# A change to a kernel

A Trainium2 kernel in raw Bass. Each change is traced through the code before it is run; then its result is given, and at the end why.

## The inputs

From the reference program:

~~~python
kernel_name = 'mk_xattn_seq_d1_seqx_r4_2646a0'
~~~

The reference program's inputs, by name, type and shape:

~~~text
x: float32 [2, 1024, 256]
ctx_1024: float32 [2, 77, 256]
L0_xattn_sa_wq: float32 [256, 256]
L0_xattn_sa_bq: float32 [256]
L0_xattn_sa_wk: float32 [256, 256]
L0_xattn_sa_bk: float32 [256]
L0_xattn_sa_wv: float32 [256, 256]
L0_xattn_sa_bv: float32 [256]
L0_xattn_sa_wo: float32 [256, 256]
L0_xattn_sa_bo: float32 [256]
L0_xattn_ca_wq: float32 [256, 256]
L0_xattn_ca_bq: float32 [256]
L0_xattn_ca_wk: float32 [256, 256]
L0_xattn_ca_bk: float32 [256]
L0_xattn_ca_wv: float32 [256, 256]
L0_xattn_ca_bv: float32 [256]
L0_xattn_ca_wo: float32 [256, 256]
L0_xattn_ca_bo: float32 [256]
L0_xattn_ln1_g: float32 [256]
L0_xattn_ln1_b: float32 [256]
L0_xattn_ln2_g: float32 [256]
L0_xattn_ln2_b: float32 [256]
L0_xattn_ln3_g: float32 [256]
L0_xattn_ln3_b: float32 [256]
L0_xattn_router_w: float32 [256, 8]
L0_xattn_router_b: float32 [8]
L0_xattn_e_w1: float32 [8, 256, 1024]
L0_xattn_e_b1: float32 [8, 1024]
L0_xattn_e_w2: float32 [8, 1024, 256]
L0_xattn_e_b2: float32 [8, 256]
~~~

## The kernel

This version passes the check below. Parts that the changes do not touch are left out, as marked.

~~~python
from contextlib import ExitStack
import concourse.bass as bass
from concourse import mybir
P = 128
B, S, D = 2, 1024, 256
SE = 77
H, HD = 16, 16
E, FF = 8, 1024
EPS = 1e-5
KC = D // P
FC = FF // P
T = B * S
NT = T // P
TB = S // P
HH = P // HD
QUAD = 4
QG = 512
NG = S // QG
BANK = 512
VW = 2 * HD
Q_PART = (0, 0, 1, 1, 0, 2)
K_PART = (0, 1, 0, 1, 2, 0)
NGR = len(Q_PART)
R_S = NGR * HD
R_M = R_S + 3
NEG = -1e30
NSLOT = (2 * T + E * (P - 1)) // P
NPARAM = 10
MORE = 11776
class Mark:
    def __init__(self, sem, value):
        self.sem, self.value = sem, value
class Engine:
    def __init__(self, sem):
        self.sem, self.count, self.queue, self.waited = sem, 0, [], {}
    def wait(self, *marks):
        for m in marks:
            if m is not None and self.waited.get(id(m.sem), 0) < m.value:
                self.waited[id(m.sem)] = m.value
                self.queue.append((lambda e, m=m: e.wait_ge(m.sem, m.value), None, 0))
    def do(self, call, *after):
        self.wait(*after)
        self.queue.append((call, None, 0))
    def mark(self, call, *after):
        self.wait(*after)
        self.count += 1
        self.queue.append((call, self.sem, 1))
        return Mark(self.sem, self.count)
    def dma(self, call, stream, *after):
        self.wait(*after)
        stream.count += 16
        self.queue.append((call, stream.sem, 16))
        return Mark(stream.sem, stream.count)
    def run(self, e):
        for call, sem, inc in self.queue:
            made = call(e)
            if sem is not None:
                made.then_inc(sem, inc)
class Stream:
    def __init__(self, sem):
        self.sem, self.count = sem, 0
class Ring:
    def __init__(self, buffers):
        self.buffers, self.free, self.at = buffers, [()] * len(buffers), -1
    def next(self):
        self.at = (self.at + 1) % len(self.buffers)
        free, self.free[self.at] = self.free[self.at], None
        assert free is not None, "a buffer is taken again before it was given back"
# ... lines 69 to 79 stand in the diff
        step()
def build(nc, x, ctx_in, par, wts, router_w, w1, b1, w2, b2, out):
    f32, bf16, i32, u32 = mybir.dt.float32, mybir.dt.bfloat16, mybir.dt.int32, mybir.dt.uint32
    ALU, ACT, AX = mybir.AluOpType, mybir.ActivationFunctionType, mybir.AxisListType
    stack = ExitStack()
    with stack:
        def sb(name, shape, dt=f32):
            return stack.enter_context(nc.sbuf_tensor(name, shape, dt))
        n_sem = [0]
        def stream(name):
            n_sem[0] += 1
            return Stream(stack.enter_context(nc.semaphore(f"dma_{name}_{n_sem[0]}")))
        PE, ACTE, DVE, POOL, SP = (Engine(stack.enter_context(nc.semaphore(f"done_{n}")))
                                   for n in ("pe", "act", "dve", "pool", "sp"))
        parts_d = nc.dram_tensor("parts_scratch", [2 * B * (H // HH), 2, 3, P, S], bf16, kind="Internal").ap()
        negm_d = nc.dram_tensor("negmax_scratch", [2 * B * (H // HH), 3, HH, S], bf16, kind="Internal").ap()
# ... lines 96 to 98 left out
        param = sb("param_rows", [P, NPARAM, D])
        ident = sb("ident", [P, P])
        identb = sb("identb", [P, P], bf16)
        mask_qk = sb("mask_qk", [P, P], bf16)
        b_qk = sb("b_qk", [P, 2, 2, KC])
# ... lines 104 to 107 left out
        mv = sb("mean_var", [P, NT, 2])
        rstd = sb("rstd", [P, NT])
        sdev = sb("sdev", [P, NT])
        pm = sb("part_max", [P, TB, HH, 2])
        negm = sb("neg_max", [P, TB, HH])
        negp = sb("neg_max_parts", [P, TB, 3, HH], bf16)
        negr = sb("neg_max_rest", [P, TB, HH])
        rsum = sb("recip_sum", [P, 2, QUAD, QUAD])
        (A_BV, A_BO, C_BV, C_BO, G1, B1N, G2, B2N, G3, B3N) = range(NPARAM)
        W_WORDS = 2 * E * KC * FF
        arena = sb("arena", [P, W_WORDS])
        more = sb("arena_more", [P, MORE])
        at = {"arena": 0, "more": 0}
        def cut(where, words):
            a = at[where]
            at[where] += words
            whole = arena if where == "arena" else more
            assert at[where] <= whole.shape[1], (where, at[where])
            return whole[:, a:a + words]
        def cut_bf(where, n):
            return cut(where, n // 2).bitcast(bf16)
        w1_sb = arena[:, 0:W_WORDS // 2]
        w2_sb = arena[:, W_WORDS // 2:W_WORDS]
        EW = KC * FF
        ka = [cut_bf("arena", HH * S).rearrange("p (h t) -> p h t", h=HH) for _ in range(2)]
# ... lines 133 to 149 stand in the diff
        at["more"] = 0
        slot_x = [cut("more", D) for _ in range(3)]
        slot_xT = [cut("more", D).rearrange("p (c n) -> p c n", c=KC) for _ in range(2)]
        bias12 = [cut("more", FF + D) for _ in range(3)]
        hid = [cut("more", FF) for _ in range(2)]
# ... lines 155 to 161 stand in the diff
        banks = Ring(work)
        pairs = Ring(st2)
        o_free = [()]
        s_x = [stream("x") for _ in range(B)]
        x_in = [SP.dma(lambda e, b=b: e.dma_start(res[:, b * TB:(b + 1) * TB, :],
                                                  x[b].rearrange("(t p) n -> p t n", p=P)), s_x[b])
                for b in range(B)]
        s_w = stream("w_self")
        for i in range(4):
            w_in = ACTE.dma(lambda e, i=i: e.dma_start(w_self[i], wts[i].rearrange("(c p) n -> p c n", p=P)), s_w)
        s_bc = stream("bias_cols")
        for a in range(2):
            for i in range(2):
                bc_in = SP.dma(lambda e, a=a, i=i: e.dma_start(
# ... lines 176 to 178 left out
        for i, row in enumerate(par["rows"]):
            par_in = SP.dma(lambda e, i=i, row=row: e.dma_start(
                param[:, i, :], row.rearrange("(o n) -> o n", o=1).to_broadcast([P, D])), s_pr)
        par_in = SP.dma(lambda e: e.dma_start(
            rbias[:, :], par["rb"].rearrange("(o n) -> o n", o=1).to_broadcast([P, E])), s_pr)
        s_wc = stream("w_cross")
        for i in range(4):
            wc_in = ACTE.dma(lambda e, i=i: e.dma_start(w_cross[i], wts[4 + i].rearrange("(c p) n -> p c n", p=P)), s_wc)
        wc_in = ACTE.dma(lambda e: e.dma_start(rw[:, :, :], router_w.rearrange("(c p) n -> p c n", p=P)), s_wc)
        wc_in = ACTE.dma(lambda e: e.dma_start(ctxn[0:SE, :, :], ctx_in.rearrange("b s n -> s b n")), s_wc)
# ... lines 189 to 196 left out
        idb_ok = DVE.mark(lambda e: e.tensor_copy(identb[:, :], ident[:, :]), id_ok)
# ... lines 198 to 209 left out
        x_t_free = [()]
        def transpose_tile(t, ready, dst, free, evac):
            i, bank, bfree = banks.next()
            PE.wait(ready, id_ok, *bfree)
# ... lines 214 to 216 left out
            src = bank[:, 0:D].rearrange("p (c n) -> p c n", c=KC)
            if evac is ACTE:
                done = ACTE.mark(lambda e: e.copy(dst, src), m, *free)
            else:
                done = DVE.mark(lambda e: e.tensor_copy(dst, src), m, *free)
            banks.release(i, done)
            return done
        def x_t_steps(b, ready, say):
            def step(t):
                say[t] = transpose_tile(b * TB + t, ready[t], xT[:, :, t * P:(t + 1) * P],
                                        x_t_free[0], ACTE if t % 2 else DVE)
# ... lines 228 to 234 stand in the diff
                self.n, self.cross, self.b, self.hh, self.slot = n, cross, b, hh, n % 2
# ... lines 236 to 242 stand in the diff
                if n0 == 0:
                    box["f"] = f_ring.next()
                fi, f, ffree = box["f"]
                w = min(BANK, n_tok - n0)
                i, bank, bfree = banks.next()
                PE.wait(w_ok, *bfree)
                for m in src_ok(n0, w):
                    PE.wait(m)
                for c in range(KC):
                    m = (PE.mark if c == KC - 1 else PE.do)(lambda e, c=c: e.matmul(
                        bank[:, 0:w], weights[:, c, st.hh * P:(st.hh + 1) * P], src(c, n0, w),
# ... lines 254 to 271 stand in the diff
                for k in range(3):
# ... lines 273 to 278 stand in the diff
                for g in range(NGR):
# ... lines 280 to 290 stand in the diff
                i, bank, bfree = banks.next()
                nk = 1 if st.cross else 4
                rows = SE if st.cross else P
                PE.wait(w_ok, *bfree)
                for k in range(nk):
                    for mk in src_ok((k0 + k) * P, rows):
                        PE.wait(mk)
                    for c in range(KC):
                        m = (PE.mark if k == nk - 1 and c == KC - 1 else PE.do)(lambda e, k=k, c=c: e.matmul(
                            bank[0:rows, k * P:(k + 1) * P], src(c, (k0 + k) * P, rows),
                            weights[:, c, st.hh * P:(st.hh + 1) * P], start=(c == 0), stop=(c == KC - 1)))
                if not st.cross:
                    x_t_free[0] = x_t_free[0] + (m,)
                bias = param[0:rows, row, st.hh * P:(st.hh + 1) * P].rearrange("p (h d) -> p h d", h=HH)
                key = "vac" if st.cross else "va"
                DVE.wait(m, par_in, *slot_free[key][st.slot])
                for k in range(nk):
                    to = vac[st.slot][0:rows, :, 0:HD] if st.cross else va[st.slot][:, k0 + k, :, 0:HD]
                    frm = bank[0:rows, k * P:(k + 1) * P].rearrange("p (h d) -> p h d", h=HH)
                    d = DVE.mark(lambda e, to=to, frm=frm: e.tensor_tensor(to, frm, bias, ALU.add))
                banks.release(i, d)
                st.va_ok = (d, const_ok)
            return [lambda k0=k0: make(k0) for k0 in range(0, 1 if st.cross else TB, 4)]
        def max_steps(st):
            box = {}
            def item(qb, c, w, h0, nh, diagonal):
                i, bank, bfree = banks.next()
                PE.wait(*st.q_ok, *st.k_ok, *bfree, mask_ok, idb_ok)
                for j in range(nh):
                    h = h0 + j
                    m = (PE.mark if j == nh - 1 and not diagonal else PE.do)(lambda e, h=h, j=j: e.matmul(
                        bank[:, j * w:(j + 1) * w], st.qa[0:R_S, h, qb * P:(qb + 1) * P],
                        st.ka[0:R_S, h, c * BANK:c * BANK + w], start=True, stop=not diagonal))
                    if diagonal:
                        m = (PE.mark if j == nh - 1 else PE.do)(lambda e, j=j: e.matmul(
                            bank[:, (j + 1) * w - P:(j + 1) * w], identb[:, :], mask_qk[:, :],
# ... lines 327 to 367 stand in the diff
                    continue
                keys = (qb + 1) * P
                for c in range((keys + BANK - 1) // BANK):
                    w = min(BANK, keys - c * BANK)
                    nh = BANK // w
# ... lines 373 to 382 stand in the diff
            nkb = lambda g: 1 if st.cross else (g + 1) * (QG // P)
            def score(g, quad, kb, pair):
                rows = SE if st.cross else P
# ... lines 386 to 392 stand in the diff
                    k0 = 0 if st.cross else kb * P
                    m = (PE.mark if j == 1 and not diagonal else PE.do)(lambda e, h=h, j=j, k0=k0: e.matmul(
                        ps[0:rows, j, 0:w], st.ka[0:R_M, h, k0:k0 + rows],
                        st.qa[0:R_M, h, g * QG + skip:(g + 1) * QG], start=True, stop=not diagonal))
                    if diagonal:
                        m = (PE.mark if j == 1 else PE.do)(lambda e, j=j: e.matmul(
                            ps[:, j, 0:P], mask_qk[:, :], identb[:, :], start=False, stop=True))
                pi, prob, pfree = pt_ring.next()
# ... lines 401 to 406 stand in the diff
                PE.wait(*st.va_ok, *(o_free[0] if first else ()))
                for pair in range(2):
                    pi, prob, x_ok, rows, skip, w = pending.pop(0)
                    PE.wait(x_ok)
                    for j in range(2):
                        c = pair * 2 + j
                        h = quad * QUAD + c
                        v = vac[st.slot][0:rows, h, :] if st.cross else va[st.slot][:, kb, h, :]
# ... lines 415 to 418 left out
            def normalise(g, quad):
                oi, o, ofree = ot_ring.next()
                if (g + quad) % 2:
                    cp = ACTE.mark(lambda e: e.copy(o, o_ps[:, :]), box["pv"], *ofree)
                else:
                    cp = DVE.mark(lambda e: e.tensor_copy(o, o_ps[:, :]), box["pv"], *ofree)
                o_free[0] = (cp,)
                box[g, quad] = (oi, o, cp)
            def divide(g, quad):
                oi, o, cp = box[g, quad]
                i, bank, bfree = banks.next()
                PE.wait(cp, *bfree)
# ... lines 431 to 438 left out
                DVE.wait(r, *onat_free[st.b])
# ... lines 440 to 464 left out
        def norm_stats(t, src, ready, k):
            m = DVE.mark(lambda e: e.bn_stats(stat[:, k, :], src), ready, *stat_free[k])
            m = DVE.mark(lambda e: e.bn_aggr(mv[:, t, :], stat[:, k, :]), m)
            stat_free[k] = (m,)
            return m
        def norm_scale(t0, n, ready):
            m = ACTE.mark(lambda e: e.activation(sdev[:, t0:t0 + n], mv[:, t0:t0 + n, 1], ACT.Sqrt,
                                                 bias=epsc[:, 0:1]), ready, const_ok)
            return DVE.mark(lambda e: e.reciprocal(rstd[:, t0:t0 + n], sdev[:, t0:t0 + n]), m)
# ... lines 474 to 483 stand in the diff
                tt = b * TB + t
                m_b = POOL.mark(lambda e: e.tensor_tensor(res[:, tt, :], res[:, tt, :], param[:, bo, :], ALU.add),
                                par_in, *x_t_src_free[b])
                i, bank, bfree = banks.next()
                PE.wait(onat_ok[b], *bfree)
                for c in range(KC):
                    m = (PE.mark if c == KC - 1 else PE.do)(lambda e, c=c: e.transpose(
                        bank[:, c * P:(c + 1) * P], onat[b][:, t, c * P:(c + 1) * P], ident[:, :]))
                onat_free[b] = (m,)
                oi, o, ofree = onT_ring.next()
                cp = ACTE.mark(lambda e: e.copy(o, bank[:, 0:D].rearrange("p (c n) -> p c n", c=KC)), m, *ofree)
                banks.release(i, cp)
                i, bank2, bfree = banks.next()
                PE.wait(cp, w_ok, *bfree)
# ... lines 498 to 501 left out
                s = DVE.mark(lambda e: e.tensor_tensor(res[:, tt, :], bank2[:, 0:D], res[:, tt, :], ALU.add), m, m_b)
                banks.release(i, s)
                box["s"] = norm_stats(tt, res[:, tt, :], s, t % 2)
            def scale():
                box["r"] = norm_scale(b * TB, TB, box["s"])
            def apply(t):
                say[t] = norm_apply(b * TB + t, box["r"], g, bn)
            return ([lambda t=t: tile(t) for t in range(TB)] + [scale]
# ... lines 510 to 531 stand in the diff
                i, bank, bfree = banks.next()
                PE.wait(wc_in, id_ok, *bfree)
                for c in range(KC):
                    m = (PE.mark if c == KC - 1 else PE.do)(lambda e, c=c: e.transpose(
                        bank[:, c * P:c * P + SE], ctxn[0:SE, b, c * P:(c + 1) * P], ident[0:SE, 0:SE]))
                d = DVE.mark(lambda e: e.tensor_copy(
                    ctxT[:, b, :, :], bank[:, 0:KC * P].rearrange("p (c n) -> p c n", c=KC)[:, :, 0:SE]), m)
                banks.release(i, d)
# ... lines 540 to 588 stand in the diff
        tbanks = Ring([b for b in work if b is not logit_ps])
        tbanks.free = [banks.free[work.index(b)] for b in tbanks.buffers]
        for t in range(NT):
            i, bank, bfree = tbanks.next()
            PE.wait(norm2[t // TB][t % TB], *bfree)
            for c in range(KC):
                m = (PE.mark if c == KC - 1 else PE.do)(lambda e, c=c, bank=bank, t=t: e.transpose(
                    bank[:, c * P:(c + 1) * P], res[:, t, c * P:(c + 1) * P], ident[:, :]))
            xi, xt, xfree = x2_ring.next()
            cp = ACTE.mark(lambda e, xt=xt, bank=bank: e.copy(xt, bank[:, 0:D].rearrange("p (c n) -> p c n", c=KC)),
                           m, *xfree)
            tbanks.release(i, cp)
            PE.wait(cp, wc_in, *lfree)
            for c in range(KC):
                m = (PE.mark if c == KC - 1 else PE.do)(lambda e, c=c, xt=xt, t=t: e.matmul(
                    logit_ps[:, t * E:(t + 1) * E], xt[:, c, :], rw[:, c, :], start=(c == 0), stop=(c == KC - 1)))
# ... lines 605 to 615 stand in the diff
            spare[0] -= n
            a = spare[1]
            spare[1] += n
            assert spare[0] >= 0
            return more[:, a:a + n].bitcast(dt)
        lg = table(NE).rearrange("p (t e) -> p t e", t=NT)
        top = table(NE).rearrange("p (t e) -> p t e", t=NT)
        topi = table(NE, u32).rearrange("p (t e) -> p t e", t=NT)
# ... lines 624 to 641 left out
        pos = sb("slot", [P, 2, NT], i32)
# ... lines 643 to 678 left out
        wgt_ok = DVE.mark(lambda e: e.tensor_tensor(wgt[:, 1, :], wgt[:, 1, :], wgt[:, 0, :], ALU.mult), m)
# ... lines 680 to 690 left out
        PE.wait(m, tri_ok, *rfree)
# ... lines 692 to 698 left out
        rank_read = m
# ... lines 700 to 703 left out
        for ex in range(1, E):
# ... lines 705 to 715 left out
        pos_ok = DVE.mark(lambda e: e.tensor_copy(pos[:, :, :], posf[:, :, :]), m)
# ... lines 717 to 721 left out
        ej_ok = DVE.mark(lambda e: e.tensor_copy(ej[:, :], ejf[:, :]), m)
# ... lines 723 to 729 left out
        mbanks.free = [(rank_read, logits_ok, lg_ok)] * 3 + [pairs.free[0] + pairs.free[1]] * 2 + [o_free[0]]
        y_free_bank = st2[0]
        hid_ring, act_ring, hidT_ring = Ring(hid), Ring(act), Ring(hidT)
        sx_ring, sxT_ring, b12_ring, sy_ring = Ring(slot_x), Ring(slot_xT), Ring(bias12), Ring(slot_y)
        ybanks = Ring([st2[0][:, 0, :], st2[0][:, 1, :]])
        ybanks.free = [pairs.free[0] + pairs.free[1]] * 2
# ... lines 736 to 739 left out
        tiles = [dict() for _ in range(NSLOT)]
        def load(j):
            t = tiles[j]
            t["xi"], t["x"], free = sx_ring.next()
            t["x_in"] = SP.dma(lambda e: e.dma_start(t["x"], xs_d[j * P:(j + 1) * P, :]), s_sx[t["xi"]],
                               scattered, *more_free, *free)
            t["bi"], t["b"], free = b12_ring.next()
            SP.wait(ej_ok, *free)
            def biases(e, which):
                if which == 0:
                    t["ex"] = e.value_load(ej[0:1, j:j + 1], min_val=0, max_val=E - 1)
                    return e.dma_start(t["b"][:, 0:FF], b1[bass.ds(t["ex"], 1), :].to_broadcast([P, FF]))
                return e.dma_start(t["b"][:, FF:FF + D], b2[bass.ds(t["ex"], 1), :].to_broadcast([P, D]))
            SP.dma(lambda e: biases(e, 0), s_b12[t["bi"]])
            t["b_in"] = SP.dma(lambda e: biases(e, 1), s_b12[t["bi"]])
        def turn(j):
            t = tiles[j]
            i, bank, bfree = mbanks.next()
            PE.wait(t["x_in"], *bfree)
            for c in range(KC):
                m = (PE.mark if c == KC - 1 else PE.do)(lambda e, c=c: e.transpose(
                    bank[:, c * P:(c + 1) * P], t["x"][:, c * P:(c + 1) * P], ident[:, :]))
            sx_ring.release(t["xi"], m)
            t["xTi"], t["xT"], free = sxT_ring.next()
            t["xT_ok"] = ACTE.mark(lambda e: e.copy(
                t["xT"], bank[:, 0:D].rearrange("p (c n) -> p c n", c=KC)), m, *free)
# ... lines 766 to 772 stand in the diff
            for n in range(FF // BANK):
                i, bank, bfree = mbanks.next()
                PE.wait(*bfree)
                for c in range(KC):
                    def mm(e, n=n, c=c, bank=bank):
                        if n == 0 and c == 0:
                            first(e)
                        return e.matmul(bank, t["xT"][:, c, :],
                                        w1_sb[:, bass.ds(t["ex_pe"] * EW + (c * FF + n * BANK), BANK)],
                                        start=(c == 0), stop=(c == KC - 1))
                    m = (PE.mark if c == KC - 1 else PE.do)(mm)
                d = DVE.mark(lambda e, n=n, bank=bank: e.tensor_tensor(
                    hd[:, n * BANK:(n + 1) * BANK], bank, t["b"][:, n * BANK:(n + 1) * BANK], ALU.add),
                    m, t["b_in"], *hfree)
                mbanks.release(i, d)
            sxT_ring.release(t["xTi"], m)
            ai, t["act"], afree = act_ring.next()
# ... lines 790 to 798 stand in the diff
                PE.wait(*bfree)
                for q in range(4):
                    c = half * 4 + q
                    m = (PE.mark if q == 3 else PE.do)(lambda e, q=q, c=c, bank=bank: e.transpose(
                        bank[:, q * P:(q + 1) * P], t["act"][:, c * P:(c + 1) * P], ident[:, :]))
                src = bank.rearrange("p (c n) -> p c n", c=4)
                dst = hT[:, half * 4:half * 4 + 4, :]
                if half == 0:
                    a = ACTE.mark(lambda e, src=src, dst=dst: e.copy(dst, src), m, *tfree)
                else:
                    a = DVE.mark(lambda e, src=src, dst=dst: e.tensor_copy(dst, src), m, *tfree)
# ... lines 810 to 815 stand in the diff
                PE.wait(t["h", c // 4])
# ... lines 817 to 823 stand in the diff
            b12_ring.release(t["bi"], d)
            t["stored"] = ACTE.dma(lambda e: e.dma_start(ys_d[j * P:(j + 1) * P, :], y), s_sy[yi], d)
            sy_ring.release(yi, t["stored"])
        DVE.wait(*more_free)
        ACTE.wait(*more_free)
        load(0)
        turn(0)
        load(1)
# ... lines 832 to 846 stand in the diff
            gi, gt, gfree = g_ring.next()
            for k in range(2):
                got = POOL.dma(lambda e, t=t, k=k, gt=gt: e.indirect_dma_start(
                    gt[:, k, :], None, ys_d, bass.IndirectOffsetOnAxis(ap=pos[:, k, t:t + 1], axis=0)),
                    s_g[gi], *stored, *gfree)
            DVE.wait(got, wgt_ok, scattered)
            m = DVE.mark(lambda e, t=t, gt=gt: e.scalar_tensor_tensor(
# ... lines 854 to 858 left out
        scaled = norm_scale(0, NT, m)
        for t in range(NT):
            m = norm_apply(t, scaled, G3, B3N)
            done = SP.dma(lambda e, t=t: e.dma_start(
                out[t // TB, (t % TB) * P:(t % TB + 1) * P, :], res[:, t, :]), s_out, m)
        SP.wait(done)
        block = stack.enter_context(nc.Block())
        @block.tensor
        def _(e):
            PE.run(e)
        @block.scalar
        def _(e):
            ACTE.run(e)
        @block.vector
        def _(e):
            DVE.run(e)
        @block.gpsimd
        def _(e):
            POOL.run(e)
        @block.sync
        def _(e):
# ... lines 880 to 902 left out
~~~

## The check

Each version is built for the chip and then run in the instruction-level simulator with its race detector on. The run must end, and the outputs must be finite and agree with the reference within bounds. A version can fail by a data race, a semaphore race, a deadlock, NaN or inf, wrong values, a read of memory that it has not written, or a refusal by the build. The simulator fills memory that was never written with NaN and refuses most reads of bytes that still belong to an earlier tile.

## Change 1, to the kernel above

~~~diff
--- before.py
+++ after.py
@@ -69,11 +69,11 @@
         return self.at, self.buffers[self.at], free
     def release(self, i, *marks):
         self.free[i] = marks
-def interleave(main, side):
+def interleave(main, side, end=0.9):
     done = 0
     for i, step in enumerate(main):
         step()
-        while done < len(side) * (i + 1) // len(main):
+        while done < min(len(side), len(side) * (i + 1) // (end * len(main))):
             side[done]()
             done += 1
     for step in side[done:]:
@@ -133,17 +133,20 @@
         va = [cut("arena", TB * HH * VW).rearrange("p (k h v) -> p k h v", k=TB, h=HH) for _ in range(2)]
         w_self = [cut("arena", KC * D).rearrange("p (c n) -> p c n", c=KC) for _ in range(4)]
         qa = [cut_bf("arena", HH * S).rearrange("p (h t) -> p h t", h=HH) for _ in range(2)]
-        w_cross = [cut("arena", KC * D).rearrange("p (c n) -> p c n", c=KC) for _ in range(4)]
+        pt = [cut("arena", 2 * QG).rearrange("p (j q) -> p j q", j=2) for _ in range(4)]
+        f_sb = [cut("arena", S)]
         kac = [cut_bf("arena", HH * 80).rearrange("p (h t) -> p h t", h=HH) for _ in range(2)]
         vac = [cut("arena", HH * VW).rearrange("p (h v) -> p h v", h=HH) for _ in range(2)]
         ctxT = cut("arena", B * KC * SE).rearrange("p (b c n) -> p b c n", b=B, c=KC)
+        w_cross = [cut("arena", KC * D).rearrange("p (c n) -> p c n", c=KC) for _ in range(3)]
+        assert at["arena"] <= W_WORDS - EW
+        at["arena"] = W_WORDS - EW
+        w_cross.append(cut("arena", KC * D).rearrange("p (c n) -> p c n", c=KC))
         ot = [cut("arena", QG) for _ in range(2)]
         ctxn = ot[0].rearrange("p (b n) -> p b n", b=B)
         onT = [cut("arena", D).rearrange("p (c n) -> p c n", c=KC) for _ in range(2)]
         xT = cut("more", KC * T // 2).rearrange("p (c n) -> p c n", c=KC)
-        pt = [cut("arena", 2 * QG).rearrange("p (j q) -> p j q", j=2) for _ in range(4)]
         onat = [cut("more", TB * D).rearrange("p (t n) -> p t n", t=TB) for _ in range(2)]
-        f_sb = [cut("arena", S)]
         part_sb = [[cut_bf("more", S) for _ in range(3)] for _ in range(2)]
         mT = cut_bf("more", S)
         y_sb = [cut("more", D) for _ in range(2)]
@@ -155,7 +158,9 @@
         act = [cut("more", FF) for _ in range(2)]
         hidT = [cut("more", FF).rearrange("p (c n) -> p c n", c=FC) for _ in range(1)]
         slot_y = [cut("more", D) for _ in range(2)]
-        gath = [cut("more", 2 * D).rearrange("p (k n) -> p k n", k=2) for _ in range(2)]
+        gath_more = [more[:, a:a + 2 * D] for a in range(0, at["more"] - 2 * D + 1, 2 * D)]
+        gath = [cut("more", 2 * D) for _ in range(2)]
+        gath_ring = [g.rearrange("p (k n) -> p k n", k=2) for g in gath + gath_more]
         st2 = [stack.enter_context(nc.psum_tensor(f"score_pair{i}", [P, 2, BANK], f32)) for i in range(2)]
         o_ps = stack.enter_context(nc.psum_tensor("out_acc", [P, BANK], f32))
         work = [stack.enter_context(nc.psum_tensor(f"work{i}", [P, BANK], f32))[:, :] for i in range(3)]
@@ -228,7 +233,7 @@
             return [lambda t=t: step(t) for t in range(TB)]
         f_ring, part_ring = Ring(f_sb), Ring(part_sb)
         slot_free = {"qa": [(), ()], "ka": [(), ()], "va": [(), ()], "kac": [(), ()], "vac": [(), ()]}
-        mT_free, pm_free, negp_free = [()], [()], [()]
+        mT_free, pm_free, negp_free = [(), ()], [(), ()], [(), ()]
         s_part = {}
         class Stage:
             def __init__(self, n, cross, b, hh):
@@ -236,7 +241,9 @@
                 self.keys = SE if cross else S
                 self.ka = (kac if cross else ka)[self.slot]
                 self.qa = qa[self.slot]
-                self.va_ok = self.q_ok = self.k_ok = self.m_ok = ()
+                self.loads = []
+                self.va_ok = self.q_ok = self.k_ok = ()
+                self.m_ok = [(), ()]
         def project_steps(st, which, src, n_tok, src_ok, weights, w_ok):
             box = {}
             def make(n0):
@@ -254,18 +261,21 @@
                         start=(c == 0), stop=(c == KC - 1)))
                 if which == 0:
                     x_t_free[0] = x_t_free[0] + (m,)
+                if n0 == 0:
+                    box["p"] = part_ring.next()
+                part, pfree = box["p"][1:]
+                bias = b_qk[:, int(st.cross), which, st.hh:st.hh + 1]
+                ACTE.do(lambda e: e.activation(part[0][:, n0:n0 + w], bank[:, 0:w], ACT.Identity, bias=bias),
+                        m, bc_in, *pfree)
                 box["made"] = ACTE.mark(lambda e: e.activation(
-                    f[:, n0:n0 + w], bank[:, 0:w], ACT.Identity,
-                    bias=b_qk[:, int(st.cross), which, st.hh:st.hh + 1]), m, bc_in, *ffree)
+                    f[:, n0:n0 + w], bank[:, 0:w], ACT.Identity, bias=bias), *ffree)
                 banks.release(i, box["made"])
             def split():
                 fi, f, _ = box["f"]
-                pi, part, pfree = part_ring.next()
+                pi, part, pfree = box["p"]
                 a, p = f[:, 0:n_tok], [q[:, 0:n_tok] for q in part]
-                POOL.wait(box["made"], *pfree)
-                m = POOL.mark(lambda e: e.tensor_copy(p[0], a))
-                m = POOL.mark(lambda e: e.tensor_tensor(a, a, p[0], ALU.subtract), m)
-                m = POOL.mark(lambda e: e.tensor_copy(p[1], a), m)
+                m = POOL.mark(lambda e: e.tensor_tensor(a, a, p[0], ALU.subtract), box["made"])
+                m = ACTE.mark(lambda e: e.copy(p[1], a), m)
                 m = POOL.mark(lambda e: e.tensor_tensor(p[2], a, p[1], ALU.subtract), m)
                 f_ring.release(fi, m)
                 out_s = s_part.setdefault(("out", pi), stream("parts_out"))
@@ -273,6 +283,8 @@
                     stored = SP.dma(lambda e, k=k: e.dma_start(parts_d[st.n, which, k, :, 0:n_tok], p[k]),
                                     out_s, m)
                 part_ring.release(pi, stored)
+                box["stored"] = stored
+            def load():
                 into = (st.qa, st.ka)[which]
                 key = "qa" if which == 0 else ("kac" if st.cross else "ka")
                 in_s = s_part.setdefault((key, st.slot), stream(f"{key}_in"))
@@ -280,11 +292,12 @@
                     loaded = SP.dma(lambda e, g=g: e.dma_start(
                         into[g * HD:(g + 1) * HD, :, 0:n_tok],
                         parts_d[st.n, which, (Q_PART, K_PART)[which][g], :, 0:n_tok]
-                        .rearrange("(h d) t -> d h t", d=HD)), in_s, stored, *slot_free[key][st.slot])
+                        .rearrange("(h d) t -> d h t", d=HD)), in_s, box["stored"], *slot_free[key][st.slot])
                 if which == 0:
                     st.q_ok = (loaded,)
                 else:
                     st.k_ok = (loaded, const_ok)
+            st.loads.append(load)
             return [lambda n0=n0: make(n0) for n0 in range(0, n_tok, BANK)] + [split]
         def v_steps(st, src, src_ok, weights, w_ok, row):
             def make(k0):
@@ -327,41 +340,49 @@
                             start=False, stop=True))
                 src = bank[:, 0:nh * w].rearrange("p (j k) -> p j k", j=nh)
                 r = DVE.mark(lambda e: e.tensor_reduce(pm[:, qb, h0:h0 + nh, c], src, AX.X, ALU.max),
-                             m, *pm_free[0])
+                             m, *pm_free[qb * P // QG])
                 banks.release(i, r)
                 box["r"] = r
-            def gather():
-                flat = negm[:, :, :].rearrange("p t h -> p (t h)")
+            def gather(g):
+                tl = slice(g * TB // NG, (g + 1) * TB // NG)
                 if st.cross:
                     m = DVE.mark(lambda e: e.tensor_scalar(
-                        negm[:, :, :], pm[:, :, :, 0], -1.0, None, ALU.mult), box["r"])
+                        negm[:, tl, :], pm[:, tl, :, 0], -1.0, None, ALU.mult), box["r"])
                 else:
                     m = DVE.mark(lambda e: e.tensor_reduce(
-                        negm[:, :, :], pm[:, :, :, :], AX.X, ALU.max, negate=True), box["r"])
-                pm_free[0] = (m,)
-                p = [negp[:, :, k, :] for k in range(3)]
-                m = DVE.mark(lambda e: e.tensor_copy(p[0], negm[:, :, :]), m, *negp_free[0])
-                m = DVE.mark(lambda e: e.tensor_tensor(negr[:, :, :], negm[:, :, :], p[0], ALU.subtract), m)
-                m = DVE.mark(lambda e: e.tensor_copy(p[1], negr[:, :, :]), m)
-                m = DVE.mark(lambda e: e.tensor_tensor(p[2], negr[:, :, :], p[1], ALU.subtract), m)
+                        negm[:, tl, :], pm[:, tl, :, :], AX.X, ALU.max, negate=True), box["r"])
+                pm_free[g] = (m,)
+                p = [negp[:, tl, k, :] for k in range(3)]
+                m = DVE.mark(lambda e: e.tensor_copy(p[0], negm[:, tl, :]), m, *negp_free[g])
+                m = DVE.mark(lambda e: e.tensor_tensor(negr[:, tl, :], negm[:, tl, :], p[0], ALU.subtract), m)
+                m = DVE.mark(lambda e: e.tensor_copy(p[1], negr[:, tl, :]), m)
+                m = DVE.mark(lambda e: e.tensor_tensor(p[2], negr[:, tl, :], p[1], ALU.subtract), m)
+                box["neg"] = m
+            def lay(g):
                 i, bank, bfree = banks.next()
-                rows = bank[0:3 * HH, :].bitcast(bf16)
-                PE.wait(m, idb_ok, *bfree)
-                for t in range(TB):
-                    t_m = (PE.mark if t == TB - 1 else PE.do)(lambda e, t=t: e.transpose(
-                        rows[:, t * P:(t + 1) * P], negp[:, t, :, :].rearrange("p k h -> p (k h)"), identb[:, :]))
-                negp_free[0] = (t_m,)
-                m = ACTE.mark(lambda e: e.copy(mT[0:3 * HH, :], rows), t_m, *mT_free[0])
+                rows = bank[0:3 * HH, 0:QG // 2].bitcast(bf16)
+                PE.wait(box["neg"], idb_ok, *bfree)
+                for t in range(QG // P):
+                    m = (PE.mark if t == QG // P - 1 else PE.do)(lambda e, t=t: e.transpose(
+                        rows[:, t * P:(t + 1) * P],
+                        negp[:, g * (QG // P) + t, :, :].rearrange("p k h -> p (k h)"), identb[:, :]))
+                negp_free[g] = (m,)
+                cols = slice(g * QG, (g + 1) * QG)
+                m = ACTE.mark(lambda e: e.copy(mT[0:3 * HH, cols], rows), m, *mT_free[g])
                 banks.release(i, m)
-                s = s_part.setdefault(("negm", 0), stream("negm_out"))
+                s = s_part.setdefault(("negm", g), stream("negm_out"))
                 stored = SP.dma(lambda e: e.dma_start(
-                    negm_d[st.n].rearrange("k h t -> (k h) t"), mT[0:3 * HH, :]), s, m)
-                mT_free[0] = (stored,)
-                s2 = s_part.setdefault(("negm_in", st.slot), stream("negm_in"))
-                st.m_ok = (SP.dma(lambda e: e.dma_start(st.qa[R_S:R_M, :, :], negm_d[st.n]), s2, stored,
-                                  *slot_free["qa"][st.slot]),)
+                    negm_d[st.n].rearrange("k h t -> (k h) t")[:, cols], mT[0:3 * HH, cols]), s, m)
+                mT_free[g] = (stored,)
+                s2 = s_part.setdefault(("negm_in", st.slot, g), stream("negm_in"))
+                st.m_ok[g] = (SP.dma(lambda e: e.dma_start(st.qa[R_S:R_M, :, cols], negm_d[st.n][:, :, cols]),
+                                     s2, stored, *slot_free["qa"][st.slot]),)
             steps = []
             for qb in range(TB):
+                if qb == TB // NG:
+                    steps.append(lambda: gather(0))
+                if qb == TB // NG + 1:
+                    steps.append(lambda: lay(0))
                 if st.cross:
                     steps += [lambda qb=qb, h0=h0: item(qb, 0, SE, h0, HH // 2, False)
                               for h0 in range(0, HH, HH // 2)]
@@ -373,10 +394,11 @@
                     last = (c + 1) * BANK >= keys
                     steps += [lambda qb=qb, c=c, w=w, h0=h0, nh=nh, last=last: item(qb, c, w, h0, nh, last)
                               for h0 in range(0, HH, nh)]
-            return steps + [gather]
+            return steps + [lambda: gather(1), lambda: lay(1)]
         pt_ring, ot_ring = Ring(pt), Ring(ot)
         rs_ring = Ring([rsum[:, i] for i in range(2)])
         onat_ok = {}
+        pt_done = [None]
         onat_free = [(), ()]
         def attend_steps(st):
             steps, pending, box = [], [], {}
@@ -386,7 +408,7 @@
                 skip = 0 if st.cross else max(0, kb * P - g * QG)
                 w = QG - skip
                 i, ps, free = pairs.next()
-                PE.wait(*st.q_ok, *st.k_ok, *st.m_ok, *free)
+                PE.wait(*st.q_ok, *st.k_ok, *st.m_ok[g], *free)
                 diagonal = not st.cross and kb * P >= g * QG
                 for j in range(2):
                     h = quad * QUAD + pair * 2 + j
@@ -401,6 +423,7 @@
                 x_ok = ACTE.mark(lambda e: e.activation(
                     prob[0:rows, :, 0:w], ps[0:rows, :, 0:w], ACT.Exp, scale=float(HD) ** -0.5), m, *pfree)
                 pairs.release(i, x_ok)
+                pt_done[0] = x_ok
                 pending.append((pi, prob, x_ok, rows, skip, w))
             def weigh(g, quad, kb):
                 first, last = kb == 0, kb == nkb(g) - 1
@@ -474,10 +497,10 @@
         def norm_apply(t, scaled, g, b, dst=None):
             src = res[:, t, :]
             dst = src if dst is None else dst
-            m = DVE.mark(lambda e: e.tensor_scalar(src, src, mv[:, t, 0:1], rstd[:, t:t + 1],
-                                                   ALU.subtract, ALU.mult), scaled)
-            m = POOL.mark(lambda e: e.tensor_tensor(src, src, param[:, g, :], ALU.mult), m, par_in)
-            return POOL.mark(lambda e: e.tensor_tensor(dst, src, param[:, b, :], ALU.add), m)
+            m = DVE.mark(lambda e: e.scalar_tensor_tensor(
+                src, src, mv[:, t, 0:1], param[:, g, :], ALU.subtract, ALU.mult), scaled, par_in)
+            return DVE.mark(lambda e: e.scalar_tensor_tensor(
+                dst, src, rstd[:, t:t + 1], param[:, b, :], ALU.mult, ALU.add), m)
         def project_out_steps(b, w_o, w_ok, bo, g, bn, say):
             box = {}
             def tile(t):
@@ -510,22 +533,28 @@
                     + [lambda t=t: apply(t) for t in range(TB)])
         x_t_src_free = {}
         xt_ok = {}
-        def self_prep(st, first):
-            steps = []
-            if first:
-                say = [None] * TB
-                xt_ok[st.b] = say
-                steps += x_t_steps(st.b, [x_in[st.b]] * TB, say)
-                def note():
-                    x_t_src_free[st.b] = tuple(say)
-                    x_t_free[0] = ()
-                steps.append(note)
-            src = lambda c, n0, w: xT[:, c, n0:n0 + w]
-            ok = lambda n0, w: xt_ok[st.b][n0 // P:(n0 + w) // P]
-            steps += project_steps(st, 0, src, S, ok, w_self[0], w_in)
-            steps += project_steps(st, 1, src, S, ok, w_self[1], w_in)
-            steps += v_steps(st, src, ok, w_self[2], w_in, A_BV)
-            return steps + max_steps(st)
+        def turn_steps(b, ready):
+            say = [None] * TB
+            xt_ok[b] = say
+            def note():
+                x_t_src_free[b] = tuple(say)
+                x_t_free[0] = ()
+            return x_t_steps(b, ready, say) + [note]
+        def x_src(st):
+            return (lambda c, n0, w: xT[:, c, n0:n0 + w],
+                    lambda n0, w: xt_ok[st.b][n0 // P:(n0 + w) // P])
+        def ctx_src(st):
+            return lambda c, n0, w: ctxT[:, st.b, c, n0:n0 + w], lambda n0, w: ctx_ok
+        def qk_steps(st):
+            src, ok = x_src(st)
+            w, w_ok = (w_cross, wc_in) if st.cross else (w_self, w_in)
+            ksrc, kok = ctx_src(st) if st.cross else (src, ok)
+            return (project_steps(st, 1, ksrc, st.keys, kok, w[1], w_ok)
+                    + project_steps(st, 0, src, S, ok, w[0], w_ok))
+        def vl_steps(st):
+            src, ok = ctx_src(st) if st.cross else x_src(st)
+            w, w_ok, row = (w_cross, wc_in, C_BV) if st.cross else (w_self, w_in, A_BV)
+            return [lambda: [load() for load in st.loads]] + v_steps(st, src, ok, w[2], w_ok, row)
         ctx_ok = []
         def ctx_steps():
             def step(b):
@@ -540,49 +569,42 @@
                 ctx_ok.append(d)
                 ot_ring.release(0, d)
             return [lambda b=b: step(b) for b in range(B)]
-        def cross_prep(st, first, norm_say):
-            steps = []
-            csrc = lambda c, n0, w: ctxT[:, st.b, c, n0:n0 + w]
-            cok = lambda n0, w: ctx_ok
-            steps += project_steps(st, 1, csrc, SE, cok, w_cross[1], wc_in)
-            steps += v_steps(st, csrc, cok, w_cross[2], wc_in, C_BV)
-            if first:
-                say = [None] * TB
-                xt_ok[st.b] = say
-                steps += x_t_steps(st.b, norm_say, say)
-                def note():
-                    x_t_src_free[st.b] = tuple(say)
-                    x_t_free[0] = ()
-                steps.append(note)
-            src = lambda c, n0, w: xT[:, c, n0:n0 + w]
-            ok = lambda n0, w: xt_ok[st.b][n0 // P:(n0 + w) // P]
-            steps += project_steps(st, 0, src, S, ok, w_cross[0], wc_in)
-            return steps + max_steps(st)
         stages = [Stage(n, n >= 4, (n // 2) % 2, n % 2) for n in range(8)]
         norm1 = [[None] * TB for _ in range(B)]
         norm2 = [[None] * TB for _ in range(B)]
         out1 = lambda b: project_out_steps(b, w_self[3], w_in, A_BO, G1, B1N, norm1[b])
         out2 = lambda b: project_out_steps(b, w_cross[3], wc_in, C_BO, G2, B2N, norm2[b])
-        for s in self_prep(stages[0], True) + ctx_steps():
-            s()
-        interleave(attend_steps(stages[0]), self_prep(stages[1], False))
-        interleave(attend_steps(stages[1]), self_prep(stages[2], True))
-        interleave(attend_steps(stages[2]), out1(0) + self_prep(stages[3], False))
-        interleave(attend_steps(stages[3]), cross_prep(stages[4], True, norm1[0]))
-        self_done = Mark(PE.sem, PE.count)
-        interleave(attend_steps(stages[4]), cross_prep(stages[5], False, None) + out1(1))
-        self_w_done = Mark(PE.sem, PE.count)
-        s_e = stream("w1_early")
-        early = 2 * (HH * S // 2 + TB * HH * VW) // EW
         w1_v = w1.rearrange("e (c p) f -> p e c f", p=P)
         w2_v = w2.rearrange("e (c p) n -> p e c n", p=P)
         w1_s = w1_sb.rearrange("p (e c f) -> p e c f", e=E, c=KC)
         w2_s = w2_sb.rearrange("p (e c n) -> p e c n", e=E, c=FC)
+        for s in (turn_steps(0, [x_in[0]] * TB) + qk_steps(stages[0]) + vl_steps(stages[0])
+                  + qk_steps(stages[1]) + ctx_steps() + max_steps(stages[0])):
+            s()
+        interleave(attend_steps(stages[0]), vl_steps(stages[1]) + turn_steps(1, [x_in[1]] * TB)
+                   + qk_steps(stages[2]) + max_steps(stages[1]))
+        interleave(attend_steps(stages[1]), vl_steps(stages[2]) + qk_steps(stages[3]) + max_steps(stages[2]))
+        interleave(attend_steps(stages[2]), vl_steps(stages[3]) + out1(0) + turn_steps(0, norm1[0])
+                   + qk_steps(stages[4]) + max_steps(stages[3]))
+        interleave(attend_steps(stages[3]), vl_steps(stages[4]) + qk_steps(stages[5]) + max_steps(stages[4]))
+        interleave(attend_steps(stages[4]), vl_steps(stages[5]) + out1(1) + max_steps(stages[5])
+                   + turn_steps(1, norm1[1]) + qk_steps(stages[6]))
+        self_done = Mark(PE.sem, PE.count)
+        s_e = stream("w1_early")
+        early = 2 * (HH * S // 2 + TB * HH * VW) // EW + 1
         for ex in range(early):
-            early_in = SP.dma(lambda e, ex=ex: e.dma_start(w1_s[:, ex], w1_v[:, ex]), s_e, self_w_done)
-        interleave(attend_steps(stages[5]), cross_prep(stages[6], True, norm1[1]))
-        interleave(attend_steps(stages[6]), out2(0) + cross_prep(stages[7], False, None))
-        for s in attend_steps(stages[7]) + out2(1):
+            early_in = SP.dma(lambda e, ex=ex: e.dma_start(w1_s[:, ex], w1_v[:, ex]), s_e, self_done)
+        interleave(attend_steps(stages[5]), vl_steps(stages[6]) + qk_steps(stages[7]) + max_steps(stages[6]))
+        interleave(attend_steps(stages[6]), vl_steps(stages[7]) + max_steps(stages[7]) + out2(0))
+        for s in attend_steps(stages[7]):
+            s()
+        attend_done = (Mark(PE.sem, PE.count), pt_done[0])
+        s_l = stream("w_late")
+        for ex in range(early, E):
+            late_in = SP.dma(lambda e, ex=ex: e.dma_start(w1_s[:, ex], w1_v[:, ex]), s_l, *attend_done)
+        for ex in range(E - 1):
+            late_in = SP.dma(lambda e, ex=ex: e.dma_start(w2_s[:, ex], w2_v[:, ex]), s_l, *attend_done)
+        for s in out2(1):
             s()
         x2_ring = onT_ring
         i_l, logit_ps, lfree = banks.next()
@@ -605,11 +627,8 @@
             x2_ring.release(xi, m)
         logits_ok = m
         attention_done = m
-        s_l = stream("w_late")
-        for ex in range(early, E):
-            late_in = SP.dma(lambda e, ex=ex: e.dma_start(w1_s[:, ex], w1_v[:, ex]), s_l, attention_done, cp)
-        for ex in range(E):
-            late_in = SP.dma(lambda e, ex=ex: e.dma_start(w2_s[:, ex], w2_v[:, ex]), s_l)
+        s_last = stream("w_last")
+        last_in = SP.dma(lambda e: e.dma_start(w2_s[:, E - 1], w2_v[:, E - 1]), s_last, attention_done, cp)
         NE = NT * E
         spare = [2 * D * len(gath), MORE - 2 * D * len(gath)]
         def table(n, dt=f32):
@@ -766,7 +785,7 @@
             mbanks.release(i, t["xT_ok"])
         def up(j):
             t = tiles[j]
-            PE.wait(t["xT_ok"], ej_ok, early_in, late_in)
+            PE.wait(t["xT_ok"], ej_ok, early_in, late_in, last_in)
             hi, hd, hfree = hid_ring.next()
             def first(e):
                 t["ex_pe"] = e.value_load(ej[0:1, j:j + 1], min_val=0, max_val=E - 1)
@@ -790,9 +809,10 @@
             t["ai"] = ai
             t["act_ok"] = ACTE.mark(lambda e: e.activation(t["act"], hd, ACT.Gelu), d, *afree)
             hid_ring.release(hi, t["act_ok"])
-        def down(j):
+        def turn_hidden(j):
             t = tiles[j]
-            ti, hT, tfree = hidT_ring.next()
+            t["hTi"], t["hT"], tfree = hidT_ring.next()
+            hT = t["hT"]
             PE.wait(t["act_ok"])
             for half in range(2):
                 i, bank, bfree = mbanks.next()
@@ -810,6 +830,9 @@
                 mbanks.release(i, a)
                 t["h", half] = a
             act_ring.release(t["ai"], m)
+        def down(j):
+            t = tiles[j]
+            hT = t["hT"]
             i, bank, bfree = ybanks.next()
             PE.wait(*bfree)
             for c in range(FC):
@@ -817,7 +840,7 @@
                 m = (PE.mark if c == FC - 1 else PE.do)(lambda e, c=c: e.matmul(
                     bank[:, 0:D], hT[:, c, :], w2_sb[:, bass.ds(t["ex_pe"] * EW + c * D, D)],
                     start=(c == 0), stop=(c == FC - 1)))
-            hidT_ring.release(ti, m)
+            hidT_ring.release(t["hTi"], m)
             yi, y, yfree = sy_ring.next()
             d = DVE.mark(lambda e: e.tensor_tensor(y, bank[:, 0:D], t["b"][:, FF:FF + D], ALU.add), m, *yfree)
             ybanks.release(i, d)
@@ -832,15 +855,19 @@
         for j in range(NSLOT):
             if j + 1 < NSLOT:
                 turn(j + 1)
+            if j >= 1:
+                turn_hidden(j - 1)
             up(j)
             if j >= 1:
                 down(j - 1)
             if j + 2 < NSLOT:
                 load(j + 2)
+        turn_hidden(NSLOT - 1)
         down(NSLOT - 1)
-        g_ring = Ring(gath)
-        g_ring.free = [(pos_ok, wgt_ok, rank_read)] * 2
-        s_g = [stream("gather") for _ in gath]
+        g_ring = Ring(gath_ring)
+        g_ring.free = [(pos_ok, wgt_ok, rank_read, Mark(DVE.sem, DVE.count), Mark(ACTE.sem, ACTE.count),
+                        Mark(PE.sem, PE.count))] * len(gath_ring)
+        s_g = [stream("gather") for _ in gath_ring]
         s_out = stream("out")
         stored = [tiles[NSLOT - 1]["stored"], tiles[NSLOT - 2]["stored"]]
         for t in range(NT):
~~~

### Trace

**Step 1, the hunks.**
- `interleave` gains `end=0.9`.
- Arena: `pt`, `f_sb` and `w_cross` are re-cut, with a jump to `W_WORDS - EW`.
- `gath` becomes `gath_ring`, using most of `more`.
- `mT_free`, `pm_free`, `negp_free` and `m_ok` become per group.
- `project_steps`: ACT writes `part[0]` and `part[1]`; loads are split into `load()`.
- `max_steps`: `gather` becomes `gather(g)` and `lay(g)`, with semaphores per g.
- `score` waits `m_ok[g]`; `pt_done` is recorded.
- `norm_apply`: two DVE instructions, no POOL.
- Prep is regrouped into `turn_steps`, `qk_steps`, `vl_steps`; the schedule is rewritten.
- Weight loads are split into early, late and last.
- MoE: `turn_hidden` is split from `down`; gather waits grow.

**Step 2, arena in words.** `W_WORDS` = 32768, `EW` = 2048. ka ends at 8192, va at 12288, w_self at 14336, qa at 22528, pt at 26624, f_sb at 27648, kac at 28288, vac at 28800, ctxT at 29108 and three w_cross at 30644. The assert compares 30644 with 30720 and holds. Then w_cross[3] reaches 31232, ot 32256, onT 32768: an exact fit. Removing the cuts of `pt` and `f_sb` lower down leaves `more` as it was.

**Step 3, `interleave`.** With i+1 = len(main), the quotient exceeds len(side) and `min` caps it. Comparing an int with a float is legal, and the index stays an int. Side steps keep their order.

**Step 4, does a weight load overwrite live data?** `early` = 12288/2048 + 1 = 7, so words 0 to 14336: ka, va, w_self. It waits `self_done`, the PE count after attend(4), `out1(1)` and qk(6). Self stages are 0 to 3; the last w_self reader is `out1(1)`. The Trainium skill's TensorE page says matmuls complete in program order, so that count covers every reader.

The late group covers w1[7] (14336 to 16384) and w2[0..6] (16384 to 30720): qa through w_cross[2]. Its wait is the PE count after attend(7) plus `pt_done`. f_sb was last used by qk(7); its POOL reader precedes the store, the load and the PE score. `out2(1)`, traced afterwards, touches w_cross[3] and onT, above 30720. That last block waits `attention_done, cp`, after the final `x2_ring` use. No overlap is left unordered, and `up` waits on all three marks.

**Step 5, deferred Q/K loads.** Could `load()` run before its box is filled, or mix semaphore counts? For stage 1, qk(1) runs in the prologue and vl(1) heads interleave 0; for stage 4, qk in interleave 2 and vl in 3; for stage 7, qk in 5 and vl in 6. `st.loads.append(load)` happens when qk's list is built, before the lambda runs. `load` waits `box["stored"]`, the count after all three stores. Parts alternate, K on 0 and Q on 1. The next stage's store on part 0 follows ACT's `*pfree` wait on that `stored`, and is queued on SP after the load. Slot frees come from attend(n-2), already traced; lines that set `slot_free` are left out, though their place in attend is unchanged by the diff.

**Step 6, the part split.** ACT writes `part[0]` unmarked, then `f` marked. The Trainium skill calls the ScalarE queue strict FIFO, so the later mark stands behind the earlier write. POOL's subtract waits `box["made"]`; ACT's `copy(p[1], a)` waits POOL; POOL's p[2] waits ACT. POOL lost its own `pfree` wait, yet inherits it through ACT. The bank is released by the second ACT read. `box["p"][1:]` unpacks to buffer and free. POOL has only SBUF operands.

**Step 7, xT and the order of its readers.** K now precedes Q, while only `which == 0` and self V add to `x_t_free`. Q follows K on PE, so Q's mark covers K. `turn_steps(1)` in interleave 0 follows vl(1), the last reader of batch 0; `turn_steps(0, norm1[0])` in interleave 2 follows vl(3) and `out1(0)`; `turn_steps(1, norm1[1])` in 4 follows `out1(1)`. `xt_ok[b]` is replaced when the list is built: in interleave 2 that is b = 0 while vl(3) reads xt_ok[1]; in 4 vl(5) reads ctxT. No step finds a `None`.

**Step 8, maxima in halves.** qb 0..3 reset under `pm_free[0]`; `gather(0)` stands before qb 4, `lay(0)` before qb 5, the other two at the end. `box["r"]` is then the last r of qb 3, and DVE order covers the rest. For `negr` and `negm` reuse, each DVE instruction waits a later DVE mark. `lay` writes 4×128 bf16 into `bank[0:24, 0:256]` bitcast, 512 columns of even runs, as the PSUM page requires for 2-byte transposes. `box["neg"]` is read by `lay(0)` before `gather(1)` replaces it.

Does the early negm load collide with the remaining max matmuls? The load writes qa rows 96 to 98; those matmuls read `0:R_S`, rows 0 to 95. Disjoint. `score` for g waits `m_ok[g]` and reads only columns of g. Streams ("negm", g) and ("negm_in", slot, g) are reused only after `mT_free[g]` or `slot_free`.

**Step 9, `norm_apply`.** ((x − mean)·g)·rstd + b equals the old formula. The second DVE instruction waits m; `scaled` is DVE's reciprocal. All operands start at partition 0, so the quadrant hazard does not arise. `out2` has POOL add into res that DVE now wrote: POOL waits `x_t_src_free[b]`, evacuations of transposes that waited norm1. Ordered.

**Step 10, MoE.** Iteration j does turn(j+1), turn_hidden(j-1), up(j), down(j-1). hidT has one buffer: taken in turn_hidden(0) at j=1, released in down(0) at j=1, taken again at j=2; last, turn_hidden(38) after down(37). act is released in turn_hidden before its second reuse. `ex_pe` of j-1 is loaded in up(j-1).

**Step 11, gather buffers.** `at["more"]` before gath is 768+512+3840+2048+2048+1024+512 = 10752; 21 extra buffers, 23 in all, each used at most once by 16 tiles. They cover slot_x, slot_xT, bias12, hid, act, hidT, slot_y. PE, ACT and DVE counts cover the compute users; the last two `stored` marks cover both slot_y buffers' reads. Input DMAs were waited on by PE or DVE. Extra semaphores: 21 here, 16 for negm, one for `w_last`; streams total 107, below the 256 on the core, of which some are reserved.

**Step 12, weighing.** No fault was found. The riskiest new access is the late w2 load over qa and pt before `out2(1)`, closed by `attend_done = (Mark(PE.sem, PE.count), pt_done[0])`. Residual doubt lies in the left-out `slot_free` and `more_free` lines. The forecast is a pass.

Verdict before the run: it passes the check (chance of passing: 83 in 100).

### Result

The version passed the check.

## Why change 1 passed

A near version failed with a data race:

~~~text
RaceCondition: Single-core race (core 0)
WRITE(arena) without proper synchronization with prior op READ(arena) which is PE instruction #2535, but this WRITE is only synchronized with PE instructions through #2532. The current op is SDMA packets on HWDGE queue of SP (qSPDynamicHW) engines 0,1,2,3,4,5,6,7,8,9,10,11,12,13,14,15 (#207 on engine 0).
Prior Instruction I-3327 :  PE Matmult wait:S[done_act]>=344 out=[dt.float32@work2_set:[[512, 128], [1, 256]]] in=[dt.float32@arena_set+30644:[[32768, 128], [1, 256]], dt.float32@arena_set+32180:[[32768, 128], [1, 128]]] start_tensor_calc=True stop_tensor_calc=False tile_size=(128, 128) tile_position=(0, 0) 
[cut]
~~~

From that version to this one:

~~~diff
--- before.py
+++ after.py
@@ -139,5 +139,8 @@
         vac = [cut("arena", HH * VW).rearrange("p (h v) -> p h v", h=HH) for _ in range(2)]
         ctxT = cut("arena", B * KC * SE).rearrange("p (b c n) -> p b c n", b=B, c=KC)
-        w_cross = [cut("arena", KC * D).rearrange("p (c n) -> p c n", c=KC) for _ in range(4)]
+        w_cross = [cut("arena", KC * D).rearrange("p (c n) -> p c n", c=KC) for _ in range(3)]
+        assert at["arena"] <= W_WORDS - EW
+        at["arena"] = W_WORDS - EW
+        w_cross.append(cut("arena", KC * D).rearrange("p (c n) -> p c n", c=KC))
         ot = [cut("arena", QG) for _ in range(2)]
         ctxn = ot[0].rearrange("p (b n) -> p b n", b=B)
~~~

The change issues most of the late weight load before `out2(1)`. `late_in` waits only on `attend_done`, while `out2(1)` still has `w_cross[3]` and `onT` to read. With `EW` = 2048, `w2_s[:, 0]` to `w2_s[:, 6]` fill arena words 16384 to 30720.

Three `w_cross` matrices end at word 30644. `at["arena"] = W_WORDS - EW` moves the fourth to 30720, so it, `ot` and `onT` lie in words 30720 to 32768. Only `w2_s[:, E - 1]` goes there, and `last_in` waits `attention_done, cp`.

The near version cut all four in a row, so `w_cross[3]` began at 30644, 76 words inside `w2_s[:, 6]`. Its message names exactly that: PE #2535 reads `arena_set+30644` with 256 columns, and `arena_set+32180`, which is `onT[0]` in that layout. The writer is an SDMA transfer from SP, ordered with PE only through #2532. That it is the `w2_s[:, 6]` load is likely; the message does not name it.

The deciding rule comes from the code and the message: an SP DMA may overwrite words that PE reads only after a wait that covers their last reader. Here the overlap is removed, so `attend_done` suffices. A chip run is not run.

The trace in hindsight. The forecast was right. Steps 2 and 4 decided it: three `w_cross` end at 30644, the jump puts the fourth at 30720, and `out2(1)` "touches w_cross[3] and onT, above 30720". Step 12 names only `attend_done` as the closing line, though that wait does not cover `out2(1)`; the placement does. Step 5 leaned on left-out `slot_free` lines, and step 12 also on left-out `more_free` lines; the pass settles both doubts for the simulator only.

To carry over. When a DMA load into reused memory is moved ahead of remaining work, compute the word range of each operand that work still reads against the range loaded; a 76-word overlap is enough for a race.
